# A change to a kernel

A Trainium2 kernel in raw Bass. Each change is traced through the code before it is run; then its result is given, and at the end why.

## The inputs

From the reference program:

~~~python
kernel_name = 'mk_conv_preact_d4_conv_nchw256_r4_035449'
~~~

The reference program's inputs, by name, type and shape:

~~~text
x: float32 [16, 64, 16, 16]
L0_conv_conv_w: float32 [68, 64]
L0_conv_conv_b: float32 [68]
L0_conv_fw3: float32 [64, 1, 3, 3]
L0_conv_fw5: float32 [64, 1, 5, 5]
L0_conv_fw7: float32 [64, 1, 7, 7]
L0_conv_key_w: float32 [1, 64]
L0_conv_key_b: float32 [1]
L0_conv_v1_w: float32 [4, 64]
L0_conv_v1_b: float32 [4]
L0_conv_ln_w: float32 [4]
L0_conv_ln_b: float32 [4]
L0_conv_v2_w: float32 [64, 4]
L0_conv_v2_b: float32 [64]
L1_conv_dw_w: float32 [64, 1, 3, 3]
L1_conv_dw_b: float32 [64]
L1_conv_om_w: float32 [216, 64]
L1_conv_om_b: float32 [216]
L1_conv_vp_w: float32 [64, 64]
L1_conv_vp_b: float32 [64]
L1_conv_op_w: float32 [64, 64]
L3_conv_alpha: float32 [64, 1, 1]
L3_conv_weight: float32 [64, 64, 3, 3]
~~~

## The kernel

This version passes the check below. Parts that the changes do not touch are left out, as marked.

~~~python
from contextlib import ExitStack
import concourse.bass as bass
from concourse import mybir
F32 = mybir.dt.float32
F16 = mybir.dt.float16
BF16 = mybir.dt.bfloat16
I32 = mybir.dt.int32
ALU = mybir.AluOpType
ACT = mybir.ActivationFunctionType
AX = mybir.AxisListType
B, C, HW, PX = 16, 64, 16, 256
P = 128
FULL = B * C * PX // P
NQ, N4 = 4, 4
G, C4, C2 = 8, 4, 2
TAPS = 9
MAPS = 27
NODE_BLOCKS = 32
REACH = 16
ARENA = 34816
SPLIT = 256.0
GN_EPS = 1e-5
SX_V1, SX_V2B, SX_DWB, SX_KEY, SX_N = 0, 32, 40, 48, 56
def bass_preact_convs(nc, x, toep3, toep5, toep7, toepd, pw0, pw1, pw2, bias_n, small_x, key_b,
# ... lines 25 to 28 left out
    with ctx:
        def sb(name, cols, dt=F32):
            return ctx.enter_context(nc.sbuf_tensor(name, [P, cols], dt))[:, :]
        def view(t, col, dims, p0=0, n=P):
            row = t.ap[0][0]
            return bass.AP(t.tensor, t.offset + p0 * row + col, [[row, n]] + [list(d) for d in dims])
        def dram(t, off, dims):
            return bass.AP(t.tensor, t.offset + off, [list(d) for d in dims])
        sems = {}
        def sem(name):
            if name not in sems:
                sems[name] = ctx.enter_context(nc.semaphore(name))
            return sems[name]
        xs = sb("xs", FULL)
        ident = sb("ident", P)
        fold4 = sb("fold4", N4)
        fold16 = sb("fold16", HW)
        mean256 = sb("mean256", P)
        ones = sb("ones", P)
        pair_mean = sb("pair_mean", P)
        xcol = sb("xcol", 1)
        valid = sb("valid", 5)
        nvalid = sb("nvalid", 5)
        iota_x = sb("iota_x", HW)
        scr16 = sb("scr16", HW)
# ... lines 54 to 58 left out
        raw0, raw1, raw2 = sb("raw0", 192), sb("raw1", 640), sb("raw2", 128)
        k1 = sb("k1", 2560)
        k2 = sb("k2", 512)
        sN = sb("sN", 13)
# ... lines 63 to 65 left out
        v2raw = sb("v2raw", 8)
        alphaT = sb("alphaT", 1)
# ... lines 68 to 75 stand in the diff
        arena = sb("arena", ARENA)
        def cut(lo, n):
            assert lo + n <= ARENA
            return arena[:, lo:lo + n]
# ... lines 80 to 90 left out
        SLOT = PX + HW
# ... lines 92 to 102 left out
        vst, vmv, vrs, rden = sm[:, 37:43], sm[:, 43:45], sm[:, 45:46], sm[:, 46:47]
        over = sm[:, 51:55]
# ... lines 105 to 124 stand in the diff
        hm = cut(10240, 4096).bitcast(F16)
        wraw, wsgn = cut(12400, TAPS * P), cut(13600, 576).bitcast(BF16)
        HM = cut(14336, 2048).bitcast(F16)
        HH = cut(16384, 3072).bitcast(F16)
# ... lines 129 to 145 left out
        ps = ctx.enter_context(nc.psum_tensor("ps", [P, 4096], F32))[:, :]
        def bank(b, n=512):
            return ps[:, b * 512:b * 512 + n]
        def turned(q, which):
# ... lines 150 to 155 left out
        CONV_PAIRS, QUADS = 3, 4
# ... lines 157 to 164 left out
        def to_rows_in(t, nq):
            return view(t, nq * 512, [(HW, HW), (PX, C2), (1, HW)])
# ... lines 167 to 174 stand in the diff
            def settle():
                dve.drain()
            dve.wait_ge(sem("iota_ready"), 2)
            for d in range(3):
# ... lines 179 to 181 left out
                dve.scalar_tensor_tensor(out=py, in0=py, scalar=float(d - 1), in1=view(ytile, 0, [(0, 3), (1, PX)]),
                                         op0=ALU.add, op1=ALU.add)
            PY, mask, PXc = omX[:, 0:W], omX[:, W:2 * W], omX[:, 2 * W:3 * W]
            dve.tensor_copy(xprime, xcol)
# ... lines 186 to 192 stand in the diff
                settle()
                dve.scalar_tensor_tensor(out=hxS, in0=hxS, scalar=-1.0, in1=hxS, op0=ALU.mult, op1=ALU.min)
                settle()
# ... lines 196 to 199 left out
                with dve.Fori(0, HW) as s:
# ... lines 201 to 207 left out
                    dve.tensor_scalar(hyS, hyS, 1.0, 0.0, ALU.add, ALU.max)
                    settle()
                    dve.tensor_tensor(out=hyS, in0=hyS, in1=mask, op=ALU.mult)
# ... lines 211 to 217 stand in the diff
                                          in1=A[:, 0:PX], op=ALU.mult)
                    settle()
                    dve.tensor_tensor(out=acc, in0=acc, in1=term, op=ALU.add)
                    settle()
                dve.memset(scr16, 0.0).then_inc(sem("slow_used"), 1)
                dve.wait_ge(sem("slow_turned"), r + 1)
                for rows in range(2):
                    dve.tensor_copy(view(Vd, rows * PX, [(2 * PX, 8), (1, PX)]), view(ps, 0, [(PX, 8), (1, PX)]))
# ... lines 226 to 232 stand in the diff
                for q in range(4):
                    ins = pe.matmul(bank(q), rot1, view(Vd, q * 4 * PX, [(2 * PX, 2), (1, PX)]), start=True, stop=True)
# ... lines 235 to 241 left out
        def bands(eng, dst, src, k, done):
            w = 128 * k
            eng.dma_start(dst, dram(src, 0, [(w, P), (1, w)])).then_inc(sem(done), 16)
# ... lines 245 to 258 left out
        def _(sp):
            for c4 in range(C4):
                sp.dma_start(quad(xs, c4), nat(x, c4)).then_inc(sem("x_in"), 16)
            sp.dma_start(sN, dram(bias_n, 0, [(13, 32), (0, 4), (1, 13)])).then_inc(sem("bias_in"), 16)
            for p, row in swapped_rows:
                sp.dma_start(view(bias0, 0, [(1, 2)], p, 16),
                             dram(bias_n, row * 13, [(2 * 13, 4), (0, 4), (1, 2)])).then_inc(sem("bias0_in"), 16)
# ... lines 266 to 273 left out
            for p, row in swapped_rows:
                sp.dma_start(raw1[p:p + 16, :], dram(pw1, row * 640, [(2 * 640, 4), (0, 4), (1, 640)])
                             ).then_inc(sem("raw1_in"), 16)
            for c in range(2):
# ... lines 278 to 283 stand in the diff
                sp.dma_start(nat(scratch_x2, c4), quad(xs, c4)).then_inc(sem("x2_out"), 16)
            sp.wait_ge(sem("x2_out"), 64)
            sp.dma_start(x2R, dram(scratch_x2, 0, [(64, P), (8192, 32), (1, 64)])).then_inc(sem("x2R_in"), 16)
            sp.wait_ge(sem("HHMM"), 8)
            for t in (HH, MM):
                sp.dma_start(t[:, 4096:6144], t[:, 0:2048]).then_inc(sem("wrap_in"), 16)
            sp.wait_ge(sem("wraw_zero"), 1)
            for b2 in range(2):
                sp.dma_start(view(wraw, b2 * 64, [(P, TAPS), (1, 64)], 64 * b2, 64),
                             dram(sign_w, 0, [(576, 64), (64, TAPS), (1, 64)])).then_inc(sem("l3_in"), 16)
            for h in (1, 0):
                sp.wait_ge(sem("x3_ready"), 2 - h)
                sp.dma_start(dram(scratch_x3, h * 131072, [(64, P), (8192, 16), (1, 64)]),
                             x3R[:, h * 1024:(h + 1) * 1024]).then_inc(sem(f"x3_out{h}"), 16)
            for i, q in enumerate((2, 3, 0, 1)):
                sp.wait_ge(sem("y_ready"), i + 1)
                sp.dma_start(dram(out, q * 65536, [(PX, P), (32768, 2), (1, PX)]),
                             view(yout, q * 512, [(PX, 2), (1, PX)])).then_inc(sem("y_out"), 16)
            sp.wait_ge(sem("y_out"), 64)
        @block.gpsimd
        def _(pool):
            done = [0]
            def link(ins):
                ins.then_inc(sem("pool_step"), 1)
                done[0] += 1
                pool.wait_ge(sem("pool_step"), done[0])
# ... lines 310 to 319 left out
            for t, w, value in ((mean256, 16, 1.0 / 256), (pair_mean, 2, 0.5)):
# ... lines 321 to 324 left out
                last = pool.affine_select(out=v, in_=v, compare_op=ALU.is_ge, fill=0.0, base=w - 1,
                                          pattern=[[w, P // w], [0, w]], channel_multiplier=-1)
                last.then_inc(sem("means_ready"), 1)
# ... lines 328 to 337 left out
            pool.wait_ge(sem("g_turned"), 4)
            pool.tensor_copy(view(v2k, 0, [(16, 8), (1, 16)], 0, 32),
# ... lines 340 to 357 stand in the diff
                v = view(shift[b], lo, [(HW, 8), (1, n)])
                pool.affine_select(out=v, in_=v, compare_op=ALU.not_equal, fill=1.0, base=-(lo + s),
# ... lines 360 to 370 left out
                               (adj_last, 0, 0, 2 * P), (identS, 0, 2 * P, P)):
                link(pool.tensor_copy(t[:, c:c + n], adj[:, s:s + n]))
# ... lines 373 to 380 stand in the diff
            pool.wait_ge(sem("turn_done"), 12)
            pool.memset(wraw, 0.0).then_inc(sem("wraw_zero"), 1)
# ... lines 383 to 392 left out
        def _(act):
            act.dma_start(raw0, dram(pw0, 0, [(192, 32), (0, 4), (1, 192)])).then_inc(sem("raw0_in"), 16)
# ... lines 395 to 399 left out
            act.dma_start(sX, dram(small_x, 0, [(SX_N, 8), (0, 16), (1, SX_N)])).then_inc(sem("smallx_in"), 16)
            act.wait_ge(sem("keyb_zero"), 1)
# ... lines 402 to 408 stand in the diff
                act.wait_ge(sem("root_asked"), roots[0])
                act.activation(dst, src, ACT.Sqrt, bias=eps[0:dst.shape[0], :] if add_eps else 0.0).then_inc(sem("root_given"), 1)
            for h in range(2):
                root(rstd[:, 2 * h:2 * h + 2], view(mv, 4 * h + 1, [(2, 2)]))
            act.wait_ge(sem("bias_in"), 16)
            act.wait_ge(sem("bias0_in"), 128)
            for i, (h, s) in enumerate(pw_order):
                act.wait_ge(sem("l0_pw"), i + 1)
                o = view(tN, h * 1024 + s * PX, [(512, 2), (1, PX)]) if s < 2 else view(gN, h * 512, [(PX, 2), (1, PX)])
                act.activation(o, view(bank(3 * h + s), 0, [(PX, 2), (1, PX)]), ACT.Identity,
                               bias=bias0[:, s:s + 1] if s < 2 else sN[:, s:s + 1]).then_inc(sem("l0_pw_bias"), 1)
# ... lines 420 to 432 left out
            def values(h):
                for s in range(2):
                    act.wait_ge(sem("value_done"), 2 * h + s + 1)
                    act.activation(view(omN[1], h * 1024 + s * PX, [(512, 2), (1, PX)]),
                                   view(bank(4 + 2 * s + h), 0, [(PX, 2), (1, PX)]),
                                   ACT.Identity, bias=sN[:, 11 + s:12 + s]).then_inc(sem("value_bias"), 1)
# ... lines 439 to 441 left out
            for t in range(QUADS):
                act.wait_ge(sem("dw_done"), t + 1)
                for c4hi in range(2):
# ... lines 445 to 450 stand in the diff
                elif js > 1:
                    act.wait_ge(sem("maps_turned"), 4 * (js - 1))
# ... lines 453 to 509 stand in the diff
                act.activation(sq[:, q * 512:(q + 1) * 512], bank(q), ACT.Square).then_inc(sem("sq"), 1)
            for q in range(4):
                if q == 1:
                    root(rs, n2, add_eps=False)
                act.activation(view(XT, q * 512, [(256, 2), (64, C4), (1, 64)]), nodes(ps, q), ACT.Copy).then_inc(sem("xt"), 1)
            for q in range(5):
                if q < 4:
                    act.wait_ge(sem("xx"), q + 1)
                    act.activation(view(hm, q * 2048, [(256, 8), (64, 2), (1, 64)]), view(xx, q * 512, [(64, 8), (0, 2), (1, 64)]),
                                   ACT.Copy).then_inc(sem("h_half"), 1)
                if q:
                    act.wait_ge(sem("m_half"), q)
                    act.activation(view(hm, q * 2048 - 1856, [(256, 8), (1, 64)]),
                                   view(hm, q * 2048 - 1920, [(256, 8), (1, 64)]), ACT.Copy).then_inc(sem("m_copy"), 1)
            for q in range(4):
                act.wait_ge(sem("turn_done"), 3 * q + 2)
                act.activation(view(HM, q * P, [(4 * P, 8), (1, P)]), view(turned(q, 1), 0, [(P, 8), (1, P)]),
                               ACT.Copy).then_inc(sem("HM"), 1)
            def span_exp(i, k):
                act.wait_ge(sem("span_done"), i + 1)
                act.activation(E[k], ps[:, (k % 2) * 2048:(k % 2 + 1) * 2048], ACT.Exp, scale=0.5 / SPLIT ** 2,
                               accum_out=rowsum[:, bass.ds(i, 1)]).then_inc(sem("exp_done"), 1)
# ... lines 532 to 537 left out
            for t in range(2):
                act.wait_ge(sem("col_near"), NODE_BLOCKS - 2 + t)
                act.wait_ge(sem("far_done"), t + 1)
                for i in range(REACH):
                    c, row = i * P, REACH * (1 - t) + i
                    ins = act.activation(E[t][:, c:c + P], ps[:, t * 2048 + c:t * 2048 + c + P], ACT.Exp,
                                         scale=0.5 / SPLIT ** 2, accum_out=row16[:, row:row + 1])
# ... lines 545 to 556 left out
        def _(dve):
            done = [0]
            def link(ins):
                ins.then_inc(sem("dve_step"), 1)
                done[0] += 1
                dve.wait_ge(sem("dve_step"), done[0])
            last, roots = [None], [0]
# ... lines 564 to 639 left out
            for m, (l, t) in enumerate(conv_order):
                dst = view(ctx_all, 2 * t * SLOT, [(SLOT, 2), (1, PX)])
# ... lines 642 to 716 left out
            def add_context(nq):
                for c2 in range(C2):
                    v = slice(nq * 512 + c2 * PX, nq * 512 + (c2 + 1) * PX)
                    dve.scalar_tensor_tensor(out=xs[:, v], in0=xs[:, v], scalar=vaddN[:, (2 * nq + c2) * HW:(2 * nq + c2) * HW + 1],
                                             in1=ctxs[0][:, v], op0=ALU.add, op1=ALU.add).then_inc(sem("x1_ready"), 1)
                dve.wait_ge(sem("x1_ready"), 2 * nq + 2)
# ... lines 723 to 725 left out
            for nq in range(NQ):
                dve.transpose(cols(xX, 0, PX, nq), to_rows_in(xh1, nq)).then_inc(sem("xX_turned"), 1)
# ... lines 728 to 846 stand in the diff
            dve.memset(scr16, 0.0).then_inc(sem("window_done"), 1)
            def add_output(q):
# ... lines 849 to 873 left out
            for q in range(4):
                for t, (dst, which) in enumerate(((HH, 0), (MM, 2))):
                    dve.wait_ge(sem("turn_done"), 3 * q + which + 1)
                    dve.tensor_copy(view(dst, q * P, [(4 * P, 8), (1, P)]),
                                    view(turned(q, which), 0, [(P, 8), (1, P)])).then_inc(sem("HHMM"), 1)
# ... lines 879 to 938 left out
        def _(pe):
            def pointwise(dst, w, nset, s, src, h, ready):
                for c2 in range(C2):
                    ins = pe.matmul(dst, w[:, (c2 * nset + s) * P:(c2 * nset + s + 1) * P],
                                    view(src, h * 1024 + c2 * PX, [(512, 2), (1, PX)]), start=(c2 == 0), stop=(c2 == 1))
                ins.then_inc(sem(ready), 1)
            def depthwise(b0, wt, k, src, t, swapped, ready):
                r = k // 2
                rows = [0] + [d for d in range(-r, r + 1) if d]
                for n, dy in enumerate(rows):
                    y0, y1 = max(0, -dy), HW - max(0, dy)
                    for i in range(2):
                        for j in range(2):
                            slot = j * QUADS + t if swapped else 2 * t + j
# ... lines 953 to 999 left out
            pe.transpose(view(bank(2), 0, [(1, 64)], 0, 16), kmax[0:64, :], ident[0:64, 0:64]).then_inc(sem("kmax_turned"), 1)
# ... lines 1001 to 1009 left out
            pe.transpose(view(bank(2), 320, [(1, HW)], 0, 32), vwide[0:16, :], ident[0:16, 0:16]).then_inc(sem("v1_turned"), 1)
# ... lines 1011 to 1014 left out
            warm_up(8)
            def values(h):
# ... lines 1017 to 1022 stand in the diff
            values(1)
            pe.wait_ge(sem("xX_turned"), 4)
            pe.wait_ge(sem("wtd_ready"), 1)
            for t in range(QUADS):
                if t == 2:
                    pe.wait_ge(sem("value_bias"), 4)
# ... lines 1029 to 1071 stand in the diff
                pe.wait_ge(sem("window_turned"), 2 * h + 2)
                for s in range(2):
                    pointwise(bank(4 + 2 * h + s), k2, 2, s, oN, h, "op_done")
            for nq in range(NQ):
                pe.wait_ge(sem("xhat2"), nq + 1)
# ... lines 1077 to 1104 left out
            def span(i, k, edges):
                if not isinstance(i, int) or i >= 2:
                    pe.wait_ge(sem("exp_done"), i - 1)
                b0 = (k % 2) * 4
# ... lines 1109 to 1147 left out
            for i, q in enumerate((2, 3, 0, 1)):
                pe.wait_ge(sem("apad"), i // 2 + 1)
                for t in range(TAPS):
                    ky, kx = divmod(t, 3)
# ... lines 1152 to 1170 left out
def lay_out(np, a):
# ... lines 1172 to 1200 left out
    w0, b0 = rows(a["L0_conv_conv_w"]), a["L0_conv_conv_b"]
# ... lines 1202 to 1205 left out
    bias = np.concatenate([outs(b0[:64]), gates(b0[64:]), groups(maps(a["L1_conv_om_b"]), 27),
# ... lines 1207 to 1219 left out
~~~

## The check

Each version is built for the chip and then run in the instruction-level simulator with its race detector on. The run must end, and the outputs must be finite and agree with the reference within bounds. A version can fail by a data race, a semaphore race, a deadlock, NaN or inf, wrong values, a read of memory that it has not written, or a refusal by the build. The simulator fills memory that was never written with NaN and refuses most reads of bytes that still belong to an earlier tile.

## Change 1, to the kernel above

~~~diff
--- before.py
+++ after.py
@@ -68,8 +68,7 @@
         minus_one, half, eps = sb("minus_one", 1), sb("half", 1), sb("eps", 1)
         ytile = sb("ytile", 2 * PX)
         rot1 = sb("rot1", P)
-        SHIFTS = (1, 0, 4, 3)
-        shift = {b: sb(f"shift{b}", P) for b in SHIFTS}
+        shift = {b: sb(f"shift{b}", P) for b in (0, 1, 3, 4)}
         stats = sb("stats", 8 * 6)
         mv = sb("mv", 16)
         rstd = sb("rstd", 8)
@@ -105,20 +104,29 @@
         oversum = sm[:, 50:51]
         flag = sb("flag", 1, I32)
         omX = cut(0, 32 * PX)
-        vsh = [cut(8192 + b * 2560, 2560) for b in range(5)]
+        vpad = cut(8192, 2560)
         hx = cut(20992, 3 * TAPS * PX)
         hy = cut(27904, 3 * TAPS * PX)
         xh1, xX, dwX = cut(20992, FULL), cut(23040, FULL), cut(25088, FULL)
         turns = sb("turns", 3 * FULL)
         dN = turns[:, 0:FULL]
         omN = [turns[:, FULL:2 * FULL], turns[:, 2 * FULL:3 * FULL]]
-        ring = [turns[:, c * 1024:(c + 1) * 1024] for c in range(3)] + [cut(4608 + c * 1024, 1024) for c in range(3)] + \
-               [turns[:, c * 1024:(c + 1) * 1024] for c in range(3, 6)]
-        RING, PRODUCTS = len(ring), 48
+        ring = [turns[:, 2304 + c * 1024:3328 + c * 1024] for c in range(3)] + [cut(19968, 1024), cut(6912, 1024)]
+        RING, SLOTS, ROW, LEAD = len(ring), 25, 5, 3
         A = sb("A", 3 * PX)
-        fold0 = turns[:, 3 * FULL - TAPS * PX:3 * FULL]
-        fold = [cut(0, TAPS * PX), cut(TAPS * PX, TAPS * PX)]
+        FOLDS = [(by, dy) for by in range(ROW) for dy in range(3) if 0 <= by - dy < 3]
+        folds = [cut(10752 + c * 2304, 2304) for c in range(4)] + [turns[:, 0:2304]]
+        folded_by = {by: max(i for i, f in enumerate(FOLDS) if f[0] == by) for by in range(ROW)}
+        SWAPPED = (3, 4, 5, 8)
+        swapped_maps = [(0, 3, 3), (1, 0, 1), (1, 4, 3), (2, 1, 1), (2, 5, 3), (3, 2, 1)]
+        sizes_y = cut(17664, TAPS * PX)
         beyond = small.bitcast(BF16)
+        def slot(s, p0=0, n=P):
+            return view(ps, (4 + s % 4) * 512 + s // 4 % 2 * PX, [(1, PX)], p0, n)
+        def terms(s, swapped):
+            by, bx = divmod(s, ROW)
+            return [(i, dx * 3 + bx - dx) for i, (b, dy) in enumerate(FOLDS) if b == by for dx in range(3)
+                    if 0 <= bx - dx < 3 and (3 * dy + dx in SWAPPED) == swapped]
         oN = dN
         XT, xx = cut(4096, 2048), cut(6144, 2048)
         sq = cut(8192, 2048)
@@ -167,8 +175,8 @@
         def cols(t, base, slot, nq):
             return view(t, base + nq, [(HW, HW), (slot, 8), (NQ, N4)])
         W = TAPS * PX
-        Vd = cut(8192, 4096)
-        acc, term = cut(15872, FULL), cut(18432, FULL)
+        Vd = cut(10752, 4096)
+        acc, term = cut(14848, FULL), cut(16896, FULL)
         hxS, hyS, prS = hx[:, 0:W], hy[:, 0:W], hy[:, W:2 * W]
         xprime, wrapped = sb("xprime", 1), sb("wrapped", 1)
         def slow_vector(dve):
@@ -186,7 +194,7 @@
             dve.memset(acc, 0.0)
             for rows in range(2):
                 dve.tensor_copy(view(Vd, rows * PX, [(2 * PX, 8), (1, PX)]),
-                                view(vsh[2], 2 * HW, [(320, 8), (1, PX)]))
+                                view(vpad, 2 * HW, [(320, 8), (1, PX)]))
             settle()
             with dve.Fori(0, HW) as r:
                 dve.tensor_scalar(hxS, PXc, xprime[:, 0:1], None, ALU.subtract)
@@ -211,7 +219,17 @@
                     settle()
                     dve.tensor_tensor(out=prS, in0=hyS, in1=hxS, op=ALU.mult)
                     settle()
-                    dve.tensor_reduce(A[:, 0:PX], view(prS, 0, [(1, PX), (PX, TAPS)]), AX.X, ALU.add)
+                    dve.tensor_reduce(A[:, 0:PX], view(prS, 0, [(1, PX), (PX, 3)]), AX.X, ALU.add)
+                    dve.tensor_reduce(A[:, PX:2 * PX], view(prS, 6 * PX, [(1, PX), (PX, 2)]), AX.X, ALU.add)
+                    dve.tensor_reduce(A[:, 2 * PX:3 * PX], view(prS, 3 * PX, [(1, PX), (PX, 3)]), AX.X, ALU.add)
+                    settle()
+                    dve.tensor_tensor(out=A[:, 0:PX], in0=A[:, 0:PX], in1=A[:, PX:2 * PX], op=ALU.add)
+                    dve.tensor_tensor(out=A[:, 2 * PX:3 * PX], in0=A[:, 2 * PX:3 * PX], in1=prS[:, 8 * PX:9 * PX], op=ALU.add)
+                    settle()
+                    for half in (0, 64):
+                        dve.tensor_copy(A[half:half + 64, PX:2 * PX], A[64 - half:128 - half, 2 * PX:3 * PX])
+                    settle()
+                    dve.tensor_tensor(out=A[:, 0:PX], in0=A[:, 0:PX], in1=A[:, PX:2 * PX], op=ALU.add)
                     settle()
                     for ch in range(8):
                         dve.tensor_tensor(out=term[:, ch * PX:(ch + 1) * PX], in0=Vd[:, bass.ds(s * HW + ch * 2 * PX, PX)],
@@ -226,7 +244,12 @@
                 settle()
                 dve.memset(scr16, 0.0).then_inc(sem("slow_copied"), 1)
             dve.wait_ge(sem("slow_copied"), HW)
-            dve.tensor_copy(ps[:, 0:FULL], acc).then_inc(sem("window_sum"), 1)
+            for half in (0, 64):
+                dve.tensor_copy(ps[half:half + 64, half * 16:half * 16 + 1024], acc[half:half + 64, 0:1024])
+                ins = dve.tensor_copy(ps[half:half + 64, 1024 - half * 16:2048 - half * 16],
+                                      acc[64 - half:128 - half, 1024:2048])
+            ins.then_inc(sem("window_sum"), 1)
+            dve.wait_ge(sem("window_sum"), 1)
         def slow_tensor(pe):
             with pe.Fori(0, HW) as r:
                 pe.wait_ge(sem("slow_used"), r + 1)
@@ -278,6 +301,18 @@
                 sp.dma_start(rawv[:, 64 * c:64 * c + 64],
                              dram(pw1, 256 + 320 * c, [(640, 32), (0, 4), (1, 64)])).then_inc(sem("rawv_in"), 16)
             sp.dma_start(alphaT[:, :], dram(alpha, 0, [(0, 2), (1, 64)])).then_inc(sem("l3_in"), 16)
+            sp.wait_ge(sem("bias_in"), 16)
+            for js, lo, n in swapped_maps:
+                for c4 in range(C4):
+                    sp.dma_start(view(sN, 3 + 2 * js, [(1, 2)], 32 * c4 + 4 * lo, 4 * n),
+                                 dram(bias_n, ((c4 ^ 2) * 8 + lo) * 13 + 3 + 2 * js, [(13, n), (0, 4), (1, 2)])
+                                 ).then_inc(sem("bias_swapped"), 16)
+            for half in range(2):
+                for c4 in range(2):
+                    for sh in range(2):
+                        row = (c4 + 2 * sh) * 8 + 4 * (sh ^ half)
+                        sp.dma_start(raw2[64 * half + 32 * c4 + 16 * sh:64 * half + 32 * c4 + 16 * sh + 16, :],
+                                     dram(pw2, row * 128, [(128, 4), (0, 4), (1, 128)])).then_inc(sem("raw2_in"), 16)
             sp.wait_ge(sem("l3_in"), 16)
             sp.wait_ge(sem("x2_ready"), 4)
             for c4 in range(C4):
@@ -340,18 +375,28 @@
                              view(v2raw, 0, [(1, 8), (0, 16)], 0, 32)).then_inc(sem("v2k_ready"), 1)
             pool.wait_ge(sem("raw1_in"), 128)
             pool.wait_ge(sem("rawv_in"), 32)
-            pool.wait_ge(sem("raw2_in"), 16)
+            pool.wait_ge(sem("raw2_in"), 128)
             for c in range(2):
                 pool.tensor_tensor(out=view(k1, c * 1280, [(4, 256), (1, 4)]), in0=view(raw1, c * 320, [(1, 256), (0, 4)]),
                                    in1=view(fold4, 0, [(0, 256), (1, 4)]), op=ALU.mult).then_inc(sem("k1_ready"), 1)
                 pool.tensor_tensor(out=view(k1, c * 1280 + 1024, [(4, 64), (1, 4)]), in0=view(rawv, c * 64, [(1, 64), (0, 4)]),
                                    in1=view(fold4, 0, [(0, 64), (1, 4)]), op=ALU.mult).then_inc(sem("k1_ready"), 1)
+            pool.wait_ge(sem("k1_ready"), 4)
+            for js, lo, n in swapped_maps:
+                for c in range(2):
+                    for s in range(2):
+                        for half in range(2):
+                            last = pool.tensor_tensor(
+                                out=view(k1, c * 1280 + (2 * js + s) * P + half * 64 + lo * 4, [(32, 2), (4, n), (1, 4)]),
+                                in0=view(raw1, c * 320 + (2 * js + s) * 32 + (1 - half) * 16 + lo, [(8, 2), (1, n), (0, 4)]),
+                                in1=view(fold4, 0, [(0, 2), (0, n), (1, 4)]), op=ALU.mult)
+            last.then_inc(sem("k1_swapped"), 1)
             pool.tensor_tensor(out=view(k2, 0, [(4, 128), (1, 4)]), in0=view(raw2, 0, [(1, 128), (0, 4)]),
                                in1=view(fold4, 0, [(0, 128), (1, 4)]), op=ALU.mult).then_inc(sem("k2_ready"), 1)
             link(pool.memset(rot1, 0.0))
             diagonal(rot1, 0, [(16, 8), (1, 15)], [[-16, 8], [-1, 15]], -1, 1, 1.0)
             diagonal(rot1, 15, [(16, 8)], [[-16, 8]], 0, 1, 1.0)
-            for b in SHIFTS:
+            for b in (0, 1, 3, 4):
                 s = b - 2
                 lo, n = max(0, -s), HW - abs(s)
                 link(pool.memset(shift[b], 0.0))
@@ -373,8 +418,37 @@
             link(pool.memset(adj16[:, 4 * P:5 * P], 0.0))
             pool.tensor_copy(ident16, ident).then_inc(sem("graph_ready"), 1)
             pool.wait_ge(sem("x1_ready"), 8)
-            for b in range(5):
-                pool.memset(vsh[b], 0.0).then_inc(sem("vsh_zero"), 1)
+            pool.memset(vpad, 0.0).then_inc(sem("vpad_zero"), 1)
+            def mask_hats(dy):
+                v = view(hy, dy * 3 * PX, [(W, 3), (1, 3 * PX)])
+                pool.tensor_tensor(out=v, in0=v, in1=view(omX, W + dy * 3 * PX, [(0, 3), (1, 3 * PX)]),
+                                   op=ALU.mult).then_inc(sem("masked_late"), 1)
+            pool.wait_ge(sem("maps_turned"), 8)
+            pool.wait_ge(sem("hats_y"), 2)
+            pool.wait_ge(sem("middle_y"), 2)
+            mask_hats(1)
+            pool.wait_ge(sem("maps_turned"), 12)
+            mask_hats(2)
+            for i in range(1, len(FOLDS)):
+                by, dy = FOLDS[i]
+                if i == 1:
+                    pool.wait_ge(sem("masked_first"), 1)
+                    pool.wait_ge(sem("masked_late"), 2)
+                    pool.wait_ge(sem("hats_x"), 1)
+                    pool.wait_ge(sem("middle_x"), 1)
+                if i == 3:
+                    pool.wait_ge(sem("over"), 1)
+                if i == 4:
+                    pool.wait_ge(sem("maps_done"), 16)
+                    pool.wait_ge(sem("maps_turned"), 16)
+                if i == 5:
+                    pool.wait_ge(sem("hats_x"), 2)
+                    pool.wait_ge(sem("middle_x"), 2)
+                if i >= len(folds):
+                    pool.wait_ge(sem("slot_ready"), ROW * (FOLDS[i - len(folds)][0] + 1))
+                pool.tensor_tensor(out=view(folds[i % len(folds)], 0, [(3 * PX, 3), (PX, 3), (1, PX)]),
+                                   in0=view(hy, (by - dy) * W + dy * 3 * PX, [(PX, 3), (0, 3), (1, PX)]),
+                                   in1=view(hx, dy * 3 * PX, [(PX, 3), (W, 3), (1, PX)]), op=ALU.mult).then_inc(sem("folded"), 1)
             pool.wait_ge(sem("window_done"), 1)
             pool.memset(colacc[:, 0:REACH * P], 0.0).then_inc(sem("col_near"), 1)
             pool.memset(colacc[:, REACH * P:48 * P], 0.0).then_inc(sem("col_far"), 1)
@@ -402,7 +476,6 @@
             act.dma_start(keyb[0:64, :], dram(key_b, 0, [(0, 64), (1, 1)])).then_inc(sem("small_in"), 16)
             act.dma_start(rowN[0:16, :], dram(row_n, 0, [(0, 16), (1, 12)])).then_inc(sem("small_in"), 16)
             act.dma_start(v2raw[0:32, :], dram(v2_w, 0, [(8, 8), (64, 4), (1, 8)])).then_inc(sem("small_in"), 16)
-            act.dma_start(raw2, dram(pw2, 0, [(128, 32), (0, 4), (1, 128)])).then_inc(sem("raw2_in"), 16)
             roots = [0]
             def root(dst, src, add_eps=True):
                 roots[0] += 1
@@ -445,6 +518,7 @@
                     v = c4hi * QUADS + t
                     act.activation(dwX[:, v * PX:(v + 1) * PX], bank(2 * t + c4hi, PX),
                                    ACT.Identity, bias=biasd[:, v:v + 1]).then_inc(sem("dw_bias"), 1)
+            act.wait_ge(sem("bias_swapped"), 64 * len(swapped_maps))
             def evacuate(js, h):
                 if js == 1:
                     act.wait_ge(sem("v0_ready"), 4)
@@ -453,57 +527,34 @@
                 for s in range(2):
                     act.wait_ge(sem("maps_done"), 4 * js + 2 * h + s + 1)
                     act.activation(view(omN[js % 2], h * 1024 + s * PX, [(512, 2), (1, PX)]),
-                                   view(bank(4 * (js % 2) + 2 * s + h), 0, [(PX, 2), (1, PX)]),
+                                   view(bank((0, 4, 0, 0)[js] + 2 * s + h), 0, [(PX, 2), (1, PX)]),
                                    ACT.Identity, bias=sN[:, 3 + 2 * js + s:4 + 2 * js + s]).then_inc(sem("maps_bias"), 1)
-            W = TAPS * PX
-            def sizes(dst, src, n, turned):
+            sized = [0]
+            def middle(dst, size, off, k, n, turned, name):
+                v = slice(k * PX, (k + n) * PX)
                 act.wait_ge(sem("maps_turned"), turned)
-                act.activation(dst[:, W:W + n], omX[:, src:src + n], ACT.Abs).then_inc(sem("sizes"), 1)
-            def go_beyond(col, dst, n):
-                act.wait_ge(sem("sizes"), col + 1)
-                act.activation(beyond[:, 0:n], dst[:, W:W + n], ACT.Relu, bias=minus_one[:, :],
-                               accum_out=over[:, col:col + 1]).then_inc(sem("over"), 1)
-            def hats_x(ky, n, sides):
-                act.wait_ge(sem("over"), 3 if ky == 0 else 4)
-                for dx in range(3):
-                    def taps(t, c):
-                        return view(t, c + (3 * ky + dx) * PX, [(3 * PX, n), (1, PX)])
-                    ins = act.activation(taps(hx, W), taps(hx, W), ACT.Identity, scale=nvalid[:, dx + 1:dx + 2],
-                                         bias=valid[:, dx + 1:dx + 2])
-                    if sides:
-                        act.activation(taps(hx, 0), taps(omX, 2 * W), ACT.Relu, scale=nvalid[:, dx:dx + 1])
-                        ins = act.activation(taps(hx, 2 * W), taps(omX, 2 * W), ACT.Relu, scale=valid[:, dx + 2:dx + 3])
-                ins.then_inc(sem("hats_x"), 1)
-            moved = [0]
-            def keep_shifted(b, b0):
-                for hh in range(2):
-                    moved[0] += 1
-                    act.wait_ge(sem("shift_done"), moved[0])
-                    act.wait_ge(sem("vsh_zero"), 5)
-                    act.activation(view(vsh[b], 2 * HW + hh * 4 * 320, [(320, 4), (1, PX)]),
-                                   view(ps, (b0 + 2 * hh) * 512, [(PX, 4), (1, PX)]), ACT.Copy).then_inc(sem("shifted"), 1)
+                act.activation(size[:, v], off[:, v], ACT.Abs).then_inc(sem("sizes"), 1)
+                sized[0] += 1
+                act.wait_ge(sem("sizes"), sized[0])
+                act.activation(dst[:, v], size[:, v], ACT.Identity, bias=minus_one[:, :]).then_inc(sem(name), 1)
+            hy1, hx1 = hy[:, W:2 * W], hx[:, W:2 * W]
             evacuate(0, 0)
             evacuate(0, 1)
             evacuate(1, 0)
-            sizes(hy, 0, 8 * PX, 4)
+            middle(hy1, sizes_y, omX[:, 0:W], 0, 8, 4, "middle_y")
             evacuate(1, 1)
-            go_beyond(0, hy, 8 * PX)
             evacuate(2, 0)
-            sizes(hy[:, 8 * PX:], 8 * PX, PX, 8)
-            go_beyond(1, hy[:, 8 * PX:], PX)
+            middle(hy1, sizes_y, omX[:, 0:W], 8, 1, 8, "middle_y")
             evacuate(2, 1)
+            act.activation(beyond[:, 0:W], sizes_y, ACT.Relu, bias=minus_one[:, :],
+                           accum_out=over[:, 0:1]).then_inc(sem("over"), 1)
             evacuate(3, 0)
-            sizes(hx, 2 * W, 6 * PX, 12)
+            middle(hx1, hx1, omX[:, 2 * W:3 * W], 0, 6, 12, "middle_x")
             evacuate(3, 1)
-            go_beyond(2, hx, 6 * PX)
-            hats_x(0, 2, False)
-            keep_shifted(1, 0)
-            sizes(hx[:, 6 * PX:], 2 * W + 6 * PX, 3 * PX, 16)
-            go_beyond(3, hx[:, 6 * PX:], 3 * PX)
-            hats_x(2, 1, True)
-            keep_shifted(0, 4)
-            keep_shifted(4, 0)
-            keep_shifted(3, 4)
+            middle(hx1, hx1, omX[:, 2 * W:3 * W], 6, 3, 16, "middle_x")
+            act.wait_ge(sem("middle_x"), 2)
+            act.wait_ge(sem("over"), 1)
+            act.activation(beyond[:, 0:W], hx1, ACT.Relu, accum_out=over[:, 1:2]).then_inc(sem("over"), 1)
             root(rstd[:, 0:4], view(mv, 1, [(2, 4)]))
             for q in range(4):
                 act.wait_ge(sem("xt_done"), q + 1)
@@ -728,119 +779,64 @@
             dve.wait_ge(sem("dw_bias"), G)
             for nq in range(NQ):
                 dve.transpose(to_rows_in(dN, nq), cols(dwX, 0, PX, nq)).then_inc(sem("dN_ready"), 1)
-            dve.wait_ge(sem("vsh_zero"), 5)
+            dve.wait_ge(sem("vpad_zero"), 1)
             for nq in range(NQ):
                 dve.wait_ge(sem("value_bias"), 2 + 2 * (nq // 2))
-                dve.transpose(cols(vsh[2], 2 * HW, 20 * HW, nq), to_rows_in(omN[1], nq)).then_inc(sem("v0_ready"), 1)
-            W = TAPS * PX
-            offy, mask = omX[:, 0:W], omX[:, W:2 * W]
+                dve.transpose(cols(vpad, 2 * HW, 20 * HW, nq), to_rows_in(omN[1], nq)).then_inc(sem("v0_ready"), 1)
+            offy, offx = omX[:, 0:W], omX[:, 2 * W:3 * W]
             def turn_maps(js):
                 for nq in range(NQ):
                     dve.wait_ge(sem("maps_bias"), 4 * js + 2 + 2 * (nq // 2))
                     dve.transpose(cols(omX, 8 * js * PX, PX, nq), to_rows_in(omN[js % 2], nq)).then_inc(sem("maps_turned"), 1)
-            def mask_hats(k, n, distances):
-                for a in distances:
-                    v = hy[:, a * W + k * PX:a * W + (k + n) * PX]
-                    dve.tensor_tensor(out=v, in0=v, in1=mask[:, k * PX:(k + n) * PX], op=ALU.mult).then_inc(sem("masked"), 1)
-            def side_hats_y(k, n):
-                dve.tensor_scalar(hy[:, 2 * W + k * PX:2 * W + (k + n) * PX], offy[:, k * PX:(k + n) * PX], 0.0, None, ALU.max)
-                dve.tensor_scalar(hy[:, k * PX:(k + n) * PX], offy[:, k * PX:(k + n) * PX], 0.0, -1.0, ALU.min,
-                                  ALU.mult).then_inc(sem("hats_y"), 1)
-            def middle_hats_y(k, n, part):
-                dve.wait_ge(sem("over"), part)
-                v = hy[:, W + k * PX:W + (k + n) * PX]
-                dve.tensor_scalar(v, v, -1.0, 1.0, ALU.mult, ALU.add).then_inc(sem("hats_y"), 1)
-            def row_folds(by, bufs):
-                first = True
-                for dy in range(3):
-                    ay = by - dy
-                    if not 0 <= ay < 3:
-                        continue
-                    link(dve.tensor_tensor(out=view(bufs[0 if first else 1], 0, [(3 * PX, 3), (PX, 3), (1, PX)]),
-                                           in0=view(hy, ay * W + dy * 3 * PX, [(PX, 3), (0, 3), (1, PX)]),
-                                           in1=view(hx, dy * 3 * PX, [(PX, 3), (W, 3), (1, PX)]), op=ALU.mult))
-                    if not first:
-                        link(dve.tensor_tensor(out=bufs[0], in0=bufs[0], in1=bufs[1], op=ALU.add))
-                    first = False
-            def row_weights(f):
-                link(dve.tensor_tensor(out=A[:, PX:2 * PX], in0=f[:, 2 * PX:3 * PX], in1=f[:, 4 * PX:5 * PX], op=ALU.add))
-                dve.tensor_tensor(out=A[:, PX:2 * PX], in0=A[:, PX:2 * PX], in1=f[:, 6 * PX:7 * PX], op=ALU.add)
-                link(dve.tensor_tensor(out=view(A, 0, [(2 * PX, 2), (1, PX)]), in0=view(f, PX, [(4 * PX, 2), (1, PX)]),
-                                       in1=view(f, 3 * PX, [(4 * PX, 2), (1, PX)]), op=ALU.add))
-                return [f[:, 0:PX], A[:, 0:PX], A[:, PX:2 * PX], A[:, 2 * PX:3 * PX], f[:, 8 * PX:9 * PX]]
+            def hats(t, off, k, n, name):
+                v = off[:, k * PX:(k + n) * PX]
+                dve.tensor_scalar(t[:, k * PX:(k + n) * PX], v, 0.0, None, ALU.min)
+                dve.tensor_scalar(t[:, 2 * W + k * PX:2 * W + (k + n) * PX], v, -1.0, 0.0, ALU.mult,
+                                  ALU.min).then_inc(sem(name), 1)
             turn_maps(0)
             dve.wait_ge(sem("maps_turned"), 4)
-            side_hats_y(0, 8)
+            hats(hy, offy, 0, 8, "hats_y")
             turn_maps(1)
             dve.wait_ge(sem("maps_turned"), 8)
-            side_hats_y(8, 1)
+            hats(hy, offy, 8, 1, "hats_y")
             dve.wait_ge(sem("hats_y"), 1)
-            mask_hats(0, 7, (0, 2))
-            middle_hats_y(0, 8, 1)
-            dve.wait_ge(sem("hats_y"), 3)
-            mask_hats(0, 7, (1,))
+            dve.wait_ge(sem("middle_y"), 1)
+            v = view(hy, 0, [(W, 3), (1, 3 * PX)])
+            dve.tensor_tensor(out=v, in0=v, in1=view(omX, W, [(0, 3), (1, 3 * PX)]), op=ALU.mult).then_inc(sem("masked_first"), 1)
             turn_maps(2)
-            middle_hats_y(8, 1, 2)
             dve.wait_ge(sem("maps_turned"), 12)
-            dve.wait_ge(sem("hats_y"), 4)
-            mask_hats(7, 2, (0, 1, 2))
-            for a in (0, 2):
-                for dx in range(3):
-                    ins = dve.tensor_scalar(view(hx, a * W + dx * PX, [(3 * PX, 2), (1, PX)]),
-                                            view(omX, 2 * W + dx * PX, [(3 * PX, 2), (1, PX)]), 0.0,
-                                            nvalid[:, dx:dx + 1] if a == 0 else valid[:, dx + 2:dx + 3],
-                                            ALU.min if a == 0 else ALU.max, ALU.mult)
-            ins.then_inc(sem("side_hats_x"), 1)
+            hats(hx, offx, 0, 6, "hats_x")
+            dve.wait_ge(sem("masked_first"), 1)
+            dve.wait_ge(sem("hats_x"), 1)
+            dve.wait_ge(sem("middle_x"), 1)
+            dve.tensor_tensor(out=view(folds[0], 0, [(3 * PX, 3), (PX, 3), (1, PX)]),
+                              in0=view(hy, 0, [(PX, 3), (0, 3), (1, PX)]),
+                              in1=view(hx, 0, [(PX, 3), (W, 3), (1, PX)]), op=ALU.mult).then_inc(sem("fold_first"), 1)
             turn_maps(3)
-            dve.wait_ge(sem("masked"), 6)
-            dve.wait_ge(sem("side_hats_x"), 1)
-            dve.wait_ge(sem("hats_x"), 1)
-            dve.wait_ge(sem("maps_done"), 16)
             dve.wait_ge(sem("maps_turned"), 16)
-            row_folds(0, (fold0,))
-            dve.wait_ge(sem("over"), 4)
-            dve.tensor_reduce(oversum, over, AX.X, ALU.add).then_inc(sem("over_rows"), 1)
-            weights = row_weights(fold0)
-            dve.wait_ge(sem("over_all"), 1)
-            dve.tensor_scalar(flag[0:1, :], bank(0)[0:1, 0:1], 0.0, None, ALU.is_gt).then_inc(sem("flag"), 1)
+            hats(hx, offx, 6, 3, "hats_x")
+            for p in range(SLOTS):
+                by, bx = divmod(p, ROW)
+                if p == 20:
+                    dve.wait_ge(sem("over"), 2)
+                    dve.tensor_reduce(oversum, over[:, 0:2], AX.X, ALU.add).then_inc(sem("over_rows"), 1)
+                if p == SLOTS - 1:
+                    dve.wait_ge(sem("over_all"), 1)
+                    dve.tensor_scalar(flag[0:1, :], bank(5)[0:1, 0:1], 0.0, None, ALU.is_gt).then_inc(sem("flag"), 1)
+                dve.wait_ge(sem("slot_ready"), p + 1)
+                for hh in range(2):
+                    m = 2 * p + hh
+                    if m >= RING:
+                        dve.wait_ge(sem("window_added"), m - RING + 1)
+                    dve.tensor_tensor(out=view(ring[m % RING], 0, [(512, 2), (PX, 2), (1, PX)]),
+                                      in0=view(vpad, 2 * hh * 320 + by * HW, [(4 * 320, 2), (320, 2), (1, PX)]),
+                                      in1=view(slot(p), 0, [(0, 2), (0, 2), (1, PX)]), op=ALU.mult).then_inc(sem("window_prod"), 1)
             dve.wait_ge(sem("flag"), 1)
             far = dve.value_load(flag[0:1, 0:1], min_val=0, max_val=1)
-            with dve.If(far == 0):
-                m = 0
-                for by in range(5):
-                    if by:
-                        dve.wait_ge(sem("window_prod"), m - 6)
-                        row_folds(by, fold)
-                        weights = row_weights(fold[0])
-                    for bx in ((2,) + SHIFTS if by == 0 else (0, 4, 1, 2, 3)):
-                        for hh in range(2):
-                            if m in (6, 8):
-                                dve.wait_ge(sem("window_prod"), m)
-                            if m == 3:
-                                dve.wait_ge(sem("hats_x"), 2)
-                            if 2 <= m < 10:
-                                dve.wait_ge(sem("shifted"), m - 1)
-                            if m >= RING and m < PRODUCTS + 2:
-                                dve.wait_ge(sem("window_added"), m - RING + 1)
-                            ins = dve.tensor_tensor(out=view(ring[m % RING], 0, [(PX, 4), (1, PX)]),
-                                                    in0=view(vsh[bx], hh * 4 * 320 + by * HW, [(320, 4), (1, PX)]),
-                                                    in1=view(weights[bx], 0, [(0, 4), (1, PX)]), op=ALU.mult)
-                            if m < PRODUCTS:
-                                ins.then_inc(sem("window_prod"), 1)
-                            else:
-                                link(ins)
-                                part = ring[(m - 2) % RING]
-                                dve.tensor_tensor(out=part, in0=part, in1=ring[m % RING],
-                                                  op=ALU.add).then_inc(sem("window_prod"), 1)
-                            m += 1
-                dve.wait_ge(sem("window_added"), PRODUCTS)
-                dve.memset(scr16, 0.0).then_inc(sem("window_sum"), 1)
-            with dve.Else():
-                dve.wait_ge(sem("maps_turned"), 16)
-                dve.wait_ge(sem("hats_x"), 2)
-                dve.wait_ge(sem("shifted"), 8)
+            dve.wait_ge(sem("window_added"), 2 * SLOTS)
+            with dve.If(far == 1):
+                dve.wait_ge(sem("folded"), len(FOLDS) - 1)
                 slow_vector(dve)
-            dve.wait_ge(sem("window_sum"), 1)
             for nq in range(NQ):
                 dve.transpose(to_rows_in(oN, nq), cols(ps, 0, PX, nq)).then_inc(sem("window_turned"), 1)
             dve.wait_ge(sem("window_turned"), 4)
@@ -1017,6 +1013,7 @@
                 for s in range(2):
                     pointwise(bank(4 + 2 * s + h), k1, 10, 8 + s, xh1, h, "value_done")
             pe.wait_ge(sem("k1_ready"), 4)
+            pe.wait_ge(sem("k1_swapped"), 1)
             pe.wait_ge(sem("xhat1"), 2)
             values(0)
             pe.wait_ge(sem("xhat1"), 4)
@@ -1029,43 +1026,67 @@
                 depthwise(2 * t, wtd, 3, xX, t, False, "dw_done")
             pe.wait_ge(sem("dN_ready"), 4)
             pe.wait_ge(sem("dw_bias"), G)
-            def size_of_offsets():
-                pe.wait_ge(sem("over_rows"), 1)
-                pe.matmul(bank(0)[0:1, 0:1], oversum, ones[:, 0:1], start=True, stop=True).then_inc(sem("over_all"), 1)
-            def shift_values(b, b0):
-                for q in range(4):
-                    ins = pe.matmul(bank(b0 + q), shift[b], view(vsh[2], 2 * HW + q * 640, [(320, 2), (1, PX)]),
-                                    start=True, stop=True)
-                    if q % 2:
-                        ins.then_inc(sem("shift_done"), 1)
+            def accumulate(p, hh):
+                by, bx = divmod(p, ROW)
+                pe.wait_ge(sem("window_prod"), 2 * p + hh + 1)
+                w = ident if bx == 2 else shift[bx]
+                for i in range(2):
+                    for j in range(2):
+                        ins = pe.matmul(view(bank(2 * i + hh), 0, [(1, 512)], 64 * j, 64),
+                                        view(w, 64 * i, [(1, 64)], 64 * i, 64),
+                                        view(ring[(2 * p + hh) % RING], 512 * (i ^ j), [(1, 512)], 64 * i, 64),
+                                        start=(p == 0), stop=(p == SLOTS - 1))
+                ins.then_inc(sem("window_added"), 1)
+            def add_term(s, i, swapped, n):
+                lists = terms(s, False), terms(s, True)
+                j = 1 - i if swapped else i
+                f, col = lists[swapped][n]
+                mine, other = len(lists[swapped]), len(lists[not swapped])
+                bx = s % ROW
+                w = ident if bx == 2 else shift[4 - bx]
+                return pe.matmul(slot(s, 64 * j, 64), view(w, 64 * i, [(1, 64)], 64 * i, 64),
+                                 view(folds[f % len(folds)], col * PX, [(1, PX)], 64 * i, 64),
+                                 start=(n == 0 and (i == 0 or other == 0)),
+                                 stop=(n == mine - 1 and (i == 1 or other == 0)))
+            def build_slots(t):
+                if t + 1 < SLOTS and (t + 1) % ROW == 0:
+                    by = (t + 1) // ROW
+                    if by == 0:
+                        pe.wait_ge(sem("fold_first"), 1)
+                    else:
+                        pe.wait_ge(sem("folded"), folded_by[by])
+                upper = [terms(t + 1, sw) if t + 1 < SLOTS else [] for sw in (False, True)]
+                lower = [terms(t, sw) if t >= 0 else [] for sw in (False, True)]
+                ins = None
+                for n in range(max(len(l) for l in upper + lower)):
+                    for s, i, l, sw in ((t + 1, 0, upper, False), (t + 1, 0, upper, True), (t, 1, lower, True),
+                                        (t, 1, lower, False)):
+                        if n < len(l[sw]):
+                            ins = add_term(s, i, sw, n)
+                if t >= 0:
+                    ins.then_inc(sem("slot_ready"), 1)
             for js in range(4):
                 for h in range(2):
                     for s in range(2):
                         if js > 1:
-                            pe.wait_ge(sem("maps_bias"), 4 * (js - 2) + 2 * h + s + 1)
-                        pointwise(bank(4 * (js % 2) + 2 * s + h), k1, 10, 2 * js + s, dN, h, "maps_done")
-            pe.wait_ge(sem("v0_ready"), 4)
+                            pe.wait_ge(sem("maps_bias"), (0, 0, 0, 8)[js] + 2 * h + s + 1)
+                        pointwise(bank((0, 4, 0, 0)[js] + 2 * s + h), k1, 10, 2 * js + s, dN, h, "maps_done")
             pe.wait_ge(sem("shift_ready"), 4)
-            pe.wait_ge(sem("maps_bias"), 12)
-            shift_values(1, 0)
+            pe.wait_ge(sem("maps_bias"), 8)
+            for t in range(-1, LEAD):
+                build_slots(t)
             pe.wait_ge(sem("maps_bias"), 16)
-            shift_values(0, 4)
-            pe.wait_ge(sem("shifted"), 2)
-            size_of_offsets()
+            for p in range(SLOTS):
+                accumulate(p, 0)
+                if p + LEAD < SLOTS:
+                    build_slots(p + LEAD)
+                elif p + LEAD == SLOTS:
+                    pe.wait_ge(sem("over_rows"), 1)
+                    pe.matmul(bank(5)[0:1, 0:1], oversum, ones[:, 0:1], start=True, stop=True).then_inc(sem("over_all"), 1)
+                accumulate(p, 1)
             pe.wait_ge(sem("flag"), 1)
-            shift_values(4, 0)
-            pe.wait_ge(sem("shifted"), 4)
-            shift_values(3, 4)
-            pe.wait_ge(sem("shifted"), 6)
             far = pe.value_load(flag[0:1, 0:1], min_val=0, max_val=1)
-            with pe.If(far == 0):
-                for m in range(PRODUCTS):
-                    pe.wait_ge(sem("window_prod"), m + 1 if m < PRODUCTS - 2 else m + 3)
-                    for q in range(2):
-                        ins = pe.matmul(bank(2 * (m % 2) + q), ident, view(ring[m % RING], 512 * q, [(1, 512)]),
-                                        start=(m < 2), stop=(m >= PRODUCTS - 2))
-                    ins.then_inc(sem("window_added"), 1)
-            with pe.Else():
+            with pe.If(far == 1):
                 slow_tensor(pe)
             pe.wait_ge(sem("k2_ready"), 1)
             for h in range(2):
~~~

### Trace

1. Hunks in order.
   - Constants and arena: `shift` is rebuilt. `vpad` is 8192–10752. `folds` 0–3 are 10752–19968 and fold 4 is `turns[0:2304]`. The ring has five buffers: `turns` 2304–5376, 19968 and 6912. `sizes_y` is 17664–19968. Weight slots sit in PSUM banks 4–7, half a bank each.
   - Slow path: `Vd`, `acc` and `term` move; `A` gains a half swap; `ps` is written in a swapped layout.
   - SP: `bias_swapped` DMAs, and `raw2` in eight DMAs.
   - Pool: swapped `k1`, masks, folds 1–8.
   - ACT: `middle` replaces the hats and the shift copies.
   - DVE: hats, fold 0, 50 products.
   - PE: `build_slots`, `accumulate`.

2. Arena. Does fold 3 (17664) overwrite live `sizes_y`? Pool at `i == 3` waits `over` 1, which ACT raises on its last read of `sizes_y`. Fold 4 covers `dN` and 256 columns of `omN[0]`; Pool at `i == 4` waits `maps_done` 16 and `maps_turned` 16, so PE and DVE have read both. Ring 0–2 cover `omN`; DVE waits `maps_turned` 16 before the loop. Ring 4, 6912–7936, covers maps 27–30, which lie past `offx` (4608–6912). The slow path's `Vd`, `acc` and `term` end at 18944; they start after `folded` 8 and `window_added` 50.

3. Swapped maps. (0,3,3) and (1,0,1) are y maps 3, 4, 5, 8. (1,4,3) and (2,1,1) are 12–14 and 17, which is 9 plus the same taps. (2,5,3) and (3,2,1) are 21–23 and 26, which is 18 plus the same taps. The bias rows use `c4 ^ 2` and the `k1` columns use `1 - half`: both swap 64-partition halves. DMA count: 6·4·16 = 384 = `64 * len(swapped_maps)`. `sN` is first filled under `bias_in`. `k1` is overwritten after `k1_ready` 4, and PE waits `k1_swapped` before its first `k1` read.

4. Hats. Sides are min(off,0) and min(−off,0); the middle is |off|−1. All three are negated tents, so hy·hx has the right sign. Is the dropped `valid` factor needed? Outside columns come from `shift`, which is memset to 0 and holds ones only inside each 16 block, and outside rows come from the zero margin of `vpad`. They contribute zero without it. Offsets past 1 set `over`.

5. Hat ordering. First mask: `hats_y` 1 and `middle_y` 1 cover taps 0–7, and the mask touches 0–2. Pool's masks wait both semaphores to 2. Fold 0 waits `masked_first`, `hats_x` 1 and `middle_x` 1. Fold 5, the first with dy=2, waits both x semaphores to 2.

6. Map banks. js0, js2 and js3 use 0–3; js1 uses 4–7. js2 waits `maps_bias` 1–4 and js3 waits 9–12, the matching evacuations. Slots in 4–7 start after `maps_bias` 8, accumulation in 0–3 after 16.

7. Fold and slot deadlock. FOLDS: i0 for by0, i1–2 for by1, i3–5 for by2, i6–7 for by3, i8 for by4. Fold 5 waits `slot_ready` 5, given by `build_slots(4)`, which needs `folded` 2. Folds 6 and 7 wait 10, from `build_slots(9)`, which needs `folded` 5. Fold 8 waits 15, from `build_slots(14)`, which needs 7. `build_slots(19)` needs 8. No cycle.

8. Product ring. PE makes slots 0–2 ready before p=0, and `build_slots(p+3)` follows `accumulate(p,0)`. m=5 waits `window_added` 1; m=25 waits 21; m=49 waits 45, all from earlier trips. At p=22 PE takes `over_rows`, posted by DVE at p=20; at p=24 DVE takes `over_all`. That closes.

9. Accumulation bits. Half j of a slot gets i=j unswapped and i=1−j swapped. With by=0 the swapped list is empty: the lower half starts by itself through `other == 0`. For mixed lists i=0 starts and i=1 continues, one bank and one half each. Slots s and s+4 share a bank, but s finishes in `build_slots(s)` and s+4 starts in `build_slots(s+3)`. A start clears bits, not data, as the Trainium skill's PSUM page states, so a finished slot keeps its values. In `accumulate`, row tile i owns banks 2i and 2i+1, so row tiles do not share these.

10. Geometry. A product at x' uses the fold at x'−(bx−2): `shift[4 - bx]`. The sum moves it back with `shift[bx]`. Output half 0 holds its own channels 0–3 and half 1's 4–7; half 1 holds half 0's 4–7, then its own 0–3. The `raw2` rows `(c4 + 2*sh)*8 + 4*(sh ^ half)` give just that order, and the slow path's copies (`half*16` = 0 or 1024) match. `A` sums taps 0–2, 6, 7 plus the swapped half's 3–5, 8.

11. Slot sharing. Does PE write slot p+4 while DVE reads slot p? `accumulate(p,0)` waits only `window_prod` 2p+1, and `build_slots(p+3)` then writes slot p+4 in bank 4+p%4, where m=2p+1 still reads slot p. The bytes differ (`s // 4 % 2 * PX`), so no value is overwritten. The bank is the same, and the skill's PSUM page calls such overlap a collision. No semaphore orders the two. In time, four 512-column fp32 matmuls of `accumulate(p,0)` stand before the write, while the DVE product covers 1024 elements and began right after its predecessor: it usually ends first. This stays an open risk, dependent on whether the check orders by bank or by bytes.

12. Row tiles 0 and 64 write one slot bank in consecutive `build_slots` calls, with other matmuls between; matmuls complete in program order. The skill warns about different row tiles in one bank, so a smaller version of the same risk remains.

13. Legality. Each product has one PSUM input. Pool's operands are all SBUF. `beyond` now needs 2304 bf16 columns; `small`'s declaration is left out. `for half` makes that name local in the Pool and slow-path functions; a use of the `half` tile there would be in left-out lines.

14. Weighing. Values, slots, waits and counts close on printed lines. The riskiest new access is the write of slot p+4 into the bank of slot p: closed for bytes by `s // 4 % 2 * PX`, and for the bank only by likely timing. A pass is the forecast, with a bank conflict as the main alternative.

Verdict before the run: it passes the check (chance of passing: 62 in 100).

### Result

The version failed with a data race.

~~~text
PsumBankConflict: PSUM bank conflict (core 0): PE WRITE(ps) and the earlier DVE READ(ps) both use PSUM bank 4, partitions 0-31, and nothing orders them: the earlier instruction is DVE instruction #221 and engine PE is only synchronized with DVE instructions through #220.
Prior Instruction I-1006 : DVE TensorTensor out=[dt.float32@turns_set+3328:[[6144, 128], [1, 1024]]] in=[dt.float32@arena_set+8832:[[34816, 128], [1280, 2], [320, 2], [1, 256]], dt.float32@ps_set+2048:[[4096, 128], [0, 2], [0, 2], [1, 256]]] op=AluOpType.mult  update:S[window_prod]++1
Current Instruction I-2056 :  PE Matmult out=[dt.float32@ps_set+2304:[[4096, 64], [1, 256]]] in=[dt.float32@arena_set+12800:[[34816, 64], [1, 256]], dt.float32@shift0_set:[[128, 64], [1, 64]]] start_tensor_calc=True stop_tensor_calc=True tile_size=(64, 64) tile_position=(0, 0) 
~~~

## Trying a fix

Step 11 found this. DVE #221, reading `ps_set+2048`, is product m=1 on slot 0; PE's write at `ps_set+2304` is slot 4 from `build_slots(3)`, also in bank 4. PE knows only #220. The repair must wait for `window_prod` 2p+2 before `build_slots(p + LEAD)`.

~~~diff
--- before.py
+++ after.py
@@ -1080,4 +1080,5 @@
                 accumulate(p, 0)
                 if p + LEAD < SLOTS:
+                    pe.wait_ge(sem("window_prod"), 2 * p + 2)
                     build_slots(p + LEAD)
                 elif p + LEAD == SLOTS:
~~~

Both products of slot p now precede slot p+4. During `build_slots(p+3)` DVE can read only slots p+1 and p+2 while PE writes p+3 and p+4: four different banks. No cycle arises, since m=2p+1 needs `slot_ready` p+1 and at most `window_added` 2p−3, both earlier. The `over_all` matmul in bank 5 follows slot 21's products. Wrong values or the row-tile sharing of step 12 could still show, so a pass is likely but not sure. Chance of passing: 79 in 100.

The patched version failed with a data race.

~~~text
PsumBankConflict: PSUM bank conflict (core 0): PE WRITE(ps) and the earlier PE WRITE(ps) both use PSUM bank 5, partitions 0-31, and nothing orders them: the earlier instruction is PE instruction #414 and engine PE is only synchronized with PE instructions through #402. PSUM collision: two Tensor Engine matmuls from different row tiles (stationary operands at SBUF partitions 0 and 64, tiling mode 64x64) write the same PSUM bank quadrant (partitions 0-63 and 0-63) without ordering. The PE array runs different row tiles of one tiling mode concurrently; on trn2 this is NRT error 1004 (PSUM_COLLISION) at 4 or more fp32 columns per matmul and silently wrong sums at 1-2 columns. Order the two with a semaphore wait, or put them on different banks. (neuron-cc's scheduler fences such pairs, in a pass concourse does not run; Tile serializes the accesses to each PSUM bank.)
[cut]
~~~

### A second try, on top of the first

The first fault is gone; the one it hid is step 12's risk. The message, which is cut, names two PE writes from row tiles 0 and 64 to bank 5, partitions 0-63: the earlier is PE #414, and PE is synchronized with itself only through #402. Slots 0 to 4 use dy=0 alone, so their swapped lists are empty and row tile i writes only its own half. Slot 5, in bank 5, is the first mixed slot: `add_term` writes half 0 from i=0 in `build_slots(4)` and from i=1 in `build_slots(5)`. The `window_prod` 6 wait between them reaches back only to earlier slots, and in-order completion does not order row tiles. Every later mixed slot needs the same wait, and `slot_ready`, raised by the last matmul of each call, supplies it: at t, count t. `accumulate` keeps row tiles in separate banks.

~~~diff
--- before.py
+++ after.py
@@ -1050,4 +1050,6 @@
                                  stop=(n == mine - 1 and (i == 1 or other == 0)))
             def build_slots(t):
+                if t > 0:
+                    pe.wait_ge(sem("slot_ready"), t)
                 if t + 1 < SLOTS and (t + 1) % ROW == 0:
                     by = (t + 1) // ROW
~~~

Calls 0 to t−1 each raise `slot_ready` once, so count t means that the upper-half matmuls of slot t have completed before row tile 64 adds to it. The wait needs only earlier PE work, so it adds no cycle. Within one call the row tiles write slots t+1 and t, which lie in different banks. Slot t+4's reuse is already ordered through DVE. What remains is a fault later in the run, or wrong values in the swapped layout. Chance of passing: 82 in 100.

The patched version passed the check.

The run confirms both orders together in this check; the patched version was not run on a chip. The patch cures both faults and keeps the two-slot banks and `LEAD` 3. It gives up PE's overlap of `build_slots(p + LEAD)` with slot p's second product; slots 1 to 4, 19, 20, 21 and 24 did not need the second wait, and p=21 did not need the first, since `build_slots(24)` writes only slot 24, in bank 4, while slot 21 lies in bank 5. "raised by the last matmul of each call" is wrong for `build_slots(-1)`, which raises nothing.

## Why change 1 failed

Two rules decide the case, both on the Trainium skill's PSUM page. TensorE writes and VectorE reads of one bank × quadrant collide when they overlap in time, even at disjoint columns, so they are to be guarded by bank × quadrant, not by address. And two TensorE writes from different row tiles of one tiling mode into one bank × quadrant need their own synchronization; program order does not supply it.

Before the change the weights lay in SBUF, in `A` and the fold buffers, so the products read no PSUM, and the window's matmuls took all 128 partitions instead of 64-row tiles.

A run on a chip could give wrong values or end in an error. Whether the DVE read and the PE write overlap on a chip is not settled here: it depends on how long the fp32 matmuls of `accumulate(p,0)` take beside the DVE product.

The trace in hindsight. Step 11 found the exact pair and wrote "No semaphore orders the two", then let two things outweigh it. The first was timing: "it usually ends first". That compared sizes and rested on no time figure, and the race detector asks for an order, not for likely timing. The second was the doubt whether the check orders "by bank or by bytes", though the PSUM page gives the bank × quadrant rule, and the result shows that the check reports a PSUM bank conflict as a data race. Step 14 repeated both, and its claim that the waits close is false: two were missing.

Step 12 was also too mild: its "matmuls complete in program order" does not keep two row tiles apart in one bank. From by = 1 the slots that have both swapped and unswapped terms (all but 19, 20, 21 and 24) put both row tiles into the same quadrants, and the first try's run reported just that. The patched version orders it with `pe.wait_ge(sem("slot_ready"), t)`.

To carry over. When a change packs two PSUM buffers into one bank and quadrant, count the semaphore value that an engine has waited for against the last access of another engine to either buffer; different columns and likely timing are no order. Where two row tiles of one tiling mode write one bank and quadrant, look for a semaphore wait or an explicit drain between them too.
